# A change to a kernel

A Trainium2 kernel in raw Bass. Each change is traced through the code before it is run; then its result is given, and at the end why.

## The inputs

From the reference program:

~~~python
kernel_name = 'mk_xattn_ffn_d1_seqx_r4_9cdcb7'
~~~

The reference program's inputs, by name, type and shape:

~~~text
x: float32 [16, 128, 1024]
ctx_4096: float32 [16, 128, 1024]
L0_ffn_gate_codes: int32 [2752, 1024]
L0_ffn_gate_scales: float32 [2752, 16]
L0_ffn_up_codes: int32 [2752, 1024]
L0_ffn_up_scales: float32 [2752, 16]
L0_ffn_down_codes: int32 [1024, 2752]
L0_ffn_down_scales: float32 [1024, 43]
~~~

## The kernel

This version passes the check below. Parts that the changes do not touch are left out, as marked.

~~~python
from contextlib import ExitStack
import concourse.bass as bass
from concourse import mybir
F32 = mybir.dt.float32
F32R = mybir.dt.float32r
I32 = mybir.dt.int32
BF16 = mybir.dt.bfloat16
ALU = mybir.AluOpType
ACT = mybir.ActivationFunctionType
AX = mybir.AxisListType
P = 128
HEADS = 8
BLOCK = 64
EPS = 1e-5
WIDE = 512
XS = 4
LR = 4
# ... lines 18 to 26 left out
        self.slot, self.round = j % 2, p * (XS // 2) + j // 2
class Steps:
    def __init__(self, sem):
        self.sem, self.base, self.local = sem, 0, 0
# ... lines 31 to 34 left out
    def enter(self, p, per, first=0):
        start = self.base + self.local - first * per
        self.base, self.local, self.start, self.per = p * per + start, 0, start, per
    def leave(self, end):
        assert self.local == self.per, (self.local, self.per)
        self.base, self.local = self.start + end * self.per, 0
def wait(eng, sem, value):
    if not (isinstance(value, int) and value <= 0):
        eng.wait_ge(sem, value)
def xattn_ffn(nc, x, ctx, gu_codes, gu_scales, d_codes, d_scales, out):
    B, C, N = x.shape
    T = B * C
    GU = gu_codes.shape[0]
    KT = d_codes.shape[0]
    HT = N // P
    TB = T // WIDE
    TT = T // P
    HALF = P // 2
    QT = WIDE // P
    FULL = KT - 1
    ITEM = HT * P
# ... lines 56 to 58 left out
    x1_dram = nc.dram_tensor("x1_scratch", (B, P, N), F32).ap()
    wd_dram = nc.dram_tensor("wd_scratch", (KT, P, N), F32).ap()
    inter_dram = nc.dram_tensor("inter_scratch", (TT, P, KT, P), F32).ap()
    with ExitStack() as st:
        def sb(name, shape, dt):
            return st.enter_context(nc.sbuf_tensor(name, shape, dt))
        def sem(name):
            return st.enter_context(nc.semaphore(name))
        with nc.sbuf_tensor("early1", [P, 2 * HT * T], F32) as early1, nc.sbuf_tensor("early2", [P, 8 * ITEM], F32) as early2:
            pass
        R1 = sb("R1", [P, 2 * HT * T], F32R)
        R2 = sb("R2", [P, 8 * ITEM], F32R)
        F = sb("F", [P, 15 * N], F32)
# ... lines 72 to 93 left out
        banks = [st.enter_context(nc.psum_tensor(f"bank{i}", [P, 2, WIDE], F32)) for i in range(4)]
        xh, xl = [R1[:, :].rearrange("p (b q t n) -> p b q t n", b=TB, q=2, t=HT)[:, :, q] for q in range(2)]
        wgu = R2[:, :].rearrange("p (s q g n) -> p s q g n", s=2, q=2, g=2)
        def f(i, n=1):
            return F[:, i * N:(i + n) * N]
# ... lines 99 to 110 left out
        pCtxT, pAttn, pX2T = [banks[i][:, :, :].rearrange("p a n -> p (a n)") for i in (0, 2, 3)]
        pRdenT, pExpkT = pAttn, pCtxT
        pDen = banks[1][:, 0, 0:HT * HEADS]
        pKV = banks[1][:, 1, 0:P]
        SLICES = B // XS
        SL = N // SLICES
        assert 4 * N <= 2 * HT * WIDE and 7 * 2 * SL + SL <= 4 * ITEM
        at0 = 3 * 2 * HT * WIDE
        fcodes = early1[:, at0:at0 + 2 * N].bitcast(I32).rearrange("p (i n) -> p i n", i=2)
        fscales = early1[:, at0 + 2 * N:at0 + 4 * N].rearrange("p (i n) -> p i n", i=2)
# ... lines 121 to 143 stand in the diff
        x1_free = [sem(f"x1_free{s}") for s in range(2)]
        veps_ready, veps2_ready = sem("veps_ready"), sem("veps2_ready")
        mv_ready, rstd_ready, nmr_ready = sem("mv_ready"), sem("rstd_ready"), sem("nmr_ready")
        mv2_ready, rstd2_ready, nmr2_ready = sem("mv2_ready"), sem("rstd2_ready"), sem("nmr2_ready")
# ... lines 148 to 161 left out
        w_ready, wh_ready, wl_ready = sem("w_ready"), sem("wh_ready"), sem("wl_ready")
        wd_stored = [sem(f"wd_stored{s}") for s in range(2)]
        gate_done, up_done, silu_ready = sem("gate_done"), sem("up_done"), sem("silu_ready")
# ... lines 165 to 185 stand in the diff
            return Batch(p, k - d)
        def mixer(engine, turn, stages):
            for k in range(XS):
                turn(0, k)
            with engine.Fori(0, LOOPS) as p:
                for k in range(XS, 2 * XS):
                    turn(p, k)
            for k in range(XS, XS + stages - 1):
                turn(LOOPS, k)
        def tokens_of(v, b):
            cols = slice(b.xslot * P, (b.xslot + 1) * P)
            if isinstance(b.n, int):
                return v[:, b.xround, :, cols]
# ... lines 199 to 206 left out
        def _(sp):
            def load_codes(slot, src):
                sp.dma_start(codes[slot], src).then_inc(codes_in[slot], 16)
            def load_scales(slot, src):
                sp.dma_start(scales[slot], src.unsqueeze(1).to_broadcast([2, BLOCK, ITEM])).then_inc(scales_in[slot], 16)
            def at(a, i):
                return a[i] if isinstance(i, int) else a[bass.ds(i, 1)].rearrange("o p n -> (o p) n")
            def load_item(n, slot, cod, scl, i):
                wait(sp, code7_ready, n - 1)
                load_codes(slot, at(cod, i))
                wait(sp, w_ready, n - 1)
                load_scales(slot, at(scl, i))
            def load_x(b):
                sp.dma_start(xs[b.xslot], at(x, b.n)).then_inc(x_in[b.xslot], 16)
            def load_ctx(b):
                sp.dma_start(cs[b.slot], at(ctx, b.n)).then_inc(ctx_in[b.slot], 16)
# ... lines 223 to 238 left out
            for i in range(2):
                sp.dma_start(fscales[:, i, :], gu_scales[i].unsqueeze(1).to_broadcast([2, BLOCK, ITEM])).then_inc(fscales_in, 16)
# ... lines 241 to 252 left out
            def store_block(c, tb, rows=None):
                s = tb % 2
                sp.wait_ge(blocks_done, c * TB + tb + 1 + TB)
                if rows is None:
                    dst = inter_dram[tb * QT:(tb + 1) * QT, :, bass.ds(c, 1), :].rearrange("q p o n -> p (q o) n")
                    sp.dma_start(dst, inter[s].rearrange("p (q n) -> p q n", q=QT)).then_inc(inter_stored[s], 16)
                    return
                for a in range(2):
                    dst = inter_dram[tb * QT:(tb + 1) * QT, a * HALF:(a + 1) * HALF, c, :].rearrange("q p n -> p q n")
                    sp.dma_start(dst, inter[s][0:HALF, :].rearrange("p (q n) -> p q n", q=QT)).then_inc(inter_stored[s], 16)
            def store_wd(c, par):
                sp.wait_ge(w_ready, c * 3 + 3)
                sp.dma_start(at(wd_dram, c), w[par]).then_inc(wd_stored[par], 16)
            with sp.Fori(0, PAIRS) as p:
                for j in range(2):
# ... lines 268 to 271 left out
                    store_block(c, 0)
                    load_item(n + 3, 1 - j, d_codes, d_scales, c + 1)
                    store_block(c, 1)
# ... lines 275 to 360 stand in the diff
            m = [own.mark(nc.gpsimd.memset(a, v)) for a, v in
                 ((ident[:, :], 0.0), (headmask[:, :], 1.0), (headsel[:, :], 1.0), (halfneg[:, :], -0.5), (one[:, :], 1.0), (eps[:, :], EPS))]
            pool.wait_ge(pool_step, m[-1])
            nc.gpsimd.affine_select(out=ident[:, :], in_=ident[:, :], compare_op=ALU.not_equal, fill=1.0, base=0,
                                    pattern=[[-1, P]], channel_multiplier=1).then_inc(consts_ready, 1)
            D = P // HEADS
            for a, cols in ((headmask[:, :].rearrange("p (h d) -> p h d", h=HEADS), D), (headsel[:, :].unsqueeze(2), 1)):
                k = own.mark(nc.gpsimd.affine_select(out=a, in_=a, compare_op=ALU.is_ge, fill=0.0, base=0,
                                                     pattern=[[-D, HEADS], [0, cols]], channel_multiplier=1))
                pool.wait_ge(pool_step, k)
                nc.gpsimd.affine_select(out=a, in_=a, compare_op=ALU.is_ge, fill=0.0, base=D - 1,
                                        pattern=[[D, HEADS], [0, cols]], channel_multiplier=-1).then_inc(consts_ready, 1)
            def inverse_root(mv_ready, n, dst, mid, src, mid_ready, ready):
                pool.wait_ge(mv_ready, n + 1)
                nc.gpsimd.tensor_tensor(mid, src, eps[:, :], ALU.add).then_inc(mid_ready, 1)
                pool.wait_ge(mid_ready, n + 1)
                nc.gpsimd.tensor_tensor(dst, mid, halfneg[:, :], ALU.pow).then_inc(ready, 1)
            def mixer_turn(p, k):
                a, b, c = batch(p, k, 0), batch(p, k, 3), batch(p, k, 1)
                g, j = slice_at(p, k)
                if a:
                    wait(pool, expq_ready, a.n)
                    inverse_root(mv_ready, a.n, rstd[:, :], veps[:, :], mv[:, 1:2], veps_ready, rstd_ready)
                if g is not None and j == XS - 1:
                    pool.wait_ge(fmerged, g * 6 + 6)
                    wait(pool, fwh_ready, g)
                    nc.gpsimd.tensor_tensor(fw, fhigh, flow, ALU.add).then_inc(fsum_ready, 1)
                if b:
                    wait(pool, x2_ready, b.n)
# ... lines 390 to 394 left out
                if j == 0 and not (isinstance(p, int) and p * XS + k == 0):
                    h = p + k // XS - 1
                    pool.wait_ge(fwh_ready, h + 1)
                    nc.gpsimd.tensor_tensor(columns(wgu[:, 0, 1], h), fw, columns(wgu[:, 0, 0], h).bitcast(F32),
                                            ALU.subtract).then_inc(fwl_ready, 1)
                if c:
                    pool.wait_ge(rden_ready, c.n + 1)
                    wait(pool, rden_turned, c.n)
                    nc.gpsimd.tensor_tensor(rdenw.rearrange("p (t d) -> p t d", d=D),
                                            rden[:, :].unsqueeze(2).to_broadcast([P, HT * HEADS, D]),
# ... lines 405 to 410 stand in the diff
                if q < LR:
                    wait(act, lines_merged, (n - 1) * 6 + [4, 4, 5, 6][q])
                else:
# ... lines 414 to 419 left out
        def _(act):
            def hi_of(n, s, c, g, par):
                act.wait_ge(w_ready, n + 1)
                wait(act, up_done, (c - 1) * TB)
                nc.scalar.activation(wgu[:, par, 0, g], w[s], ACT.Copy).then_inc(wh_ready, 1)
            def flines_of(g, qs):
# ... lines 426 to 429 left out
                for q in qs:
                    wait(act, fmerged, (g - 1) * 6 + [4, 4, 5, 6][q] if q < LR else g * 6 + [1, 1, 2, 3][q - LR])
                    slope, offset = LINES[q]
                    nc.scalar.activation(flines[q % LR], fcode7, ACT.Copy, bias=offset, scale=slope).then_inc(fline_ready, 1)
            def mixer_turn(p, k):
                a, b, c = batch(p, k, 0), batch(p, k, 3), batch(p, k, 2)
                g, j = slice_at(p, k)
                if a:
                    act.wait_ge(nmr_ready, a.n + 1)
                    wait(act, attn_done, a.n - 1)
                    nc.scalar.activation(expq[a.slot], xs[a.xslot], ACT.Exp, bias=nmr[:, :], scale=rstd[:, :]).then_inc(expq_ready, 1)
                    act.wait_ge(kmax_ready, a.n + 1)
                    wait(act, expk_turned, a.n)
                    wait(act, rksum_ready, a.n)
# ... lines 444 to 464 left out
            def silu_of(c, tb):
                act.wait_ge(gate_done, c * TB + tb + 1)
                act.wait_ge(blocks_done, c * TB + tb - 1 + TB)
                nc.scalar.activation(silu[tb % 2], banks[tb][:, 0, :], ACT.Silu).then_inc(silu_ready, 1)
# ... lines 469 to 490 left out
            c = FULL - 1
# ... lines 492 to 494 left out
            hi_of(NI - 2, 1, FULL, 0, 1)
# ... lines 496 to 499 left out
            def last_block(tb):
                s = tb % 2
                act.wait_ge(gate_done, FULL * TB + tb + 1)
                act.wait_ge(blocks_done, FULL * TB + tb - 1 + TB)
# ... lines 504 to 546 stand in the diff
            def after(token):
                dve.wait_ge(dve_step, token)
            for i in range(TB):
                nc.vector.memset(credit[:, i:i + 1], 0.0).then_inc(blocks_done, 1)
            for s in range(2):
                nc.vector.memset(credit[:, TB + s:TB + s + 1], 0.0).then_inc(x1_free[s], 16)
            def centre(s, uses):
                dve.wait_ge(codes_in[s], uses)
                nc.vector.tensor_scalar(code7[s], codes[s], CENTRE, None, ALU.subtract).then_inc(code7_ready, 1)
            def merge(n, s, uses, middle=None, w_free=None):
                at = lambda q: lines[q % LR]
                vt = nc.vector
                dve.wait_ge(line_ready, n * 8 + 2)
                vt.scalar_tensor_tensor(low, at(0), 0.0, at(1), ALU.min, ALU.min).then_inc(lines_merged, 1)
                for q in (2, 3):
                    dve.wait_ge(line_ready, n * 8 + q + 1)
                    dve.wait_ge(lines_merged, n * 6 + q - 1)
                    vt.tensor_tensor(low, low, at(q), ALU.min).then_inc(lines_merged, 1)
# ... lines 565 to 567 left out
                vt.tensor_tensor(high, at(4), at(5), ALU.max).then_inc(lines_merged, 1)
                for q in (6, 7):
                    dve.wait_ge(line_ready, n * 8 + q + 1)
                    dve.wait_ge(lines_merged, n * 6 + q - 2)
                    vt.tensor_tensor(high, high, at(q), ALU.max).then_inc(lines_merged, 1)
# ... lines 573 to 576 left out
                dve.wait_ge(scales_in[s], uses)
                vt.tensor_tensor(w[s], w[s], scales[s], ALU.mult).then_inc(w_ready, 1)
            def lo_of(m, s, g, par):
                dve.wait_ge(wh_ready, m + 1)
                nc.vector.tensor_tensor(wgu[:, par, 1, g], w[s], wgu[:, par, 0, g].bitcast(F32), ALU.subtract).then_inc(wl_ready, 1)
# ... lines 582 to 589 left out
            def fmerge(g, j, i):
                if g is None or j not in (1, 2):
                    return
                dst, op = (flow, ALU.min) if j == 1 else (fhigh, ALU.max)
# ... lines 594 to 651 left out
            def chunk_pair(p):
                for j in range(2):
                    c = p * 2 + j
                    n = p * 6 + 2 + 3 * j
                    def uses(i):
# ... lines 657 to 686 left out
            lo_of(2 * FULL, 1, 0, 1)
            block_out(c, 1)
            merge(NI - 1, 0, loads(NI - 1), None, (wd_stored[0], 16 * (FULL // 2 + 1)))
            block_out(c, 2)
            block_out(c, 3)
            def last_block(tb):
                s = tb % 2
# ... lines 694 to 749 stand in the diff
                for t in range(HT):
                    i = pe.transpose(dst[:, t * P:(t + 1) * P], src[:, t * P:(t + 1) * P], ident[:, :])
                return i
            def mixer_turn(p, k):
                a, b, c = [batch(p, k, i) for i in range(3)]
                if a:
                    pe.wait_ge(ctx_in[a.slot], (a.round + 1) * 16)
                    wait(pe, expkT_ready, a.n)
                    turn_tiles(pCtxT, cs[a.slot]).then_inc(ctx_turned, 1)
                if b:
                    pe.wait_ge(rdenw_ready, b.n + 1)
                    wait(pe, x1_ready, b.n)
                    turn_tiles(pRdenT, rdenw).then_inc(rden_turned, 1)
                if a:
                    pe.wait_ge(expq_ready, a.n + 1)
                    wait(pe, rden_ready, a.n)
# ... lines 766 to 779 left out
                if a:
                    pe.wait_ge(expkT_ready, a.n + 1)
                    wait(pe, kvs_ready, a.n)
# ... lines 783 to 792 left out
            def products(dst, par, g, tb):
                for t in range(HT):
                    hi, lo = (wgu[:, par, q, g, t * P:(t + 1) * P] for q in range(2))
# ... lines 796 to 799 left out
            def gate(c, par, tb):
                pe.wait_ge(blocks_done, c * TB + tb + 1)
                if tb == 0:
                    pe.wait_ge(wl_ready, c * 2 + 1)
                products(banks[tb][:, 0, :], par, 0, tb).then_inc(gate_done, 1)
            def up(c, par, tb):
                if tb == 0:
                    pe.wait_ge(wl_ready, c * 2 + 2)
                products(banks[tb][:, 1, :], par, 1, tb).then_inc(up_done, 1)
# ... lines 809 to 823 left out
            with pe.Fori(0, PAIRS) as p:
                for j in range(2):
                    chunk(p * 2 + (1 + j), 1 - j)
            for tb in range(TB):
# ... lines 828 to 873 stand in the diff
    import concourse.bacc as bacc
    from concourse.bass_utils import run_bass_kernel_spmd as run
    x, ctx = np.ascontiguousarray(x), np.ascontiguousarray(ctx_4096)
    I, H = L0_ffn_gate_codes.shape
    full, half = I // P, I % P
    def turned(codes, scales, a, b):
        c = np.asarray(codes)[a:b].T.reshape(H // P, P, b - a).transpose(1, 0, 2)
        s = np.asarray(scales)[a:b].T.reshape(H // P, 2, b - a).transpose(1, 0, 2)
# ... lines 882 to 892 left out
    dc, ds = np.asarray(L0_ffn_down_codes).T, np.asarray(L0_ffn_down_scales).T
# ... lines 894 to 906 left out
~~~

## The check

Each version is built for the chip and then run in the instruction-level simulator with its race detector on. The run must end, and the outputs must be finite and agree with the reference within bounds. A version can fail by a data race, a semaphore race, a deadlock, NaN or inf, wrong values, a read of memory that it has not written, or a refusal by the build. The simulator fills memory that was never written with NaN and refuses most reads of bytes that still belong to an earlier tile.

## Change 1, to the kernel above

~~~diff
--- before.py
+++ after.py
@@ -121,23 +121,35 @@
         small = [early2[:, 4 * ITEM + i * 2 * SL:4 * ITEM + (i + 1) * 2 * SL].rearrange("p (i n) -> p i n", i=2) for i in range(7)]
         flines, flow, fhigh, fw = small[0:LR], small[LR], small[LR + 1], small[LR + 2]
         fcode7 = early2[:, 4 * ITEM + 14 * SL:4 * ITEM + 15 * SL].bitcast(BF16).rearrange("p (i n) -> p i n", i=2)
-        HW = KT * WIDE
-        IT = KT * P
-        wdh, wdl = [R1[:, 0:2 * HW].rearrange("p (k q n) -> p k q n", k=KT, q=2)[:, :, q] for q in range(2)]
-        WB = 2 * HT * WIDE // (2 * WIDE)
-        ih = [R2[:, 0:IT], R1[:, 2 * HW:2 * HW + IT]]
-        il = [R1[:, 2 * HW + IT:2 * HW + 2 * IT], R1[:, 2 * HW + 2 * IT:2 * HW + 3 * IT]]
-        FS = 15
-        rest = [IT, IT + WIDE, 5 * ITEM, 5 * ITEM + WIDE, 7 * ITEM, 7 * ITEM + WIDE, 4 * ITEM]
-        stage = [F[:, k * WIDE:(k + 1) * WIDE] for k in range(FS)] + \
-                [R2[:, a:a + WIDE].bitcast(F32) for a in rest]
-        it = [F[:, FS * WIDE + s * IT:FS * WIDE + (s + 1) * IT] for s in range(2)]
-        free = FS * WIDE + 2 * IT
-        xo = [F[:, free + s * WIDE:free + (s + 1) * WIDE] for s in range(2)]
-        yo = [F[:, free + (2 + s) * WIDE:free + (3 + s) * WIDE] for s in range(2)]
-        assert 2 * HW + 3 * IT <= 2 * HT * T and IT + 2 * WIDE <= 4 * ITEM and FS + len(rest) == KT
-        assert free >= 13 * N and free + 4 * WIDE <= 15 * N and IT <= 4 * ITEM
-        GROUPS = [(0, 4), (4, 8), (8, 12), (12, FS), (FS, FS + 2), (FS + 2, FS + 4), (FS + 4, FS + 6), (FS + 6, KT)]
+        NR = FULL // 4
+        NM = TT // 2
+        NG = NR * NM
+        KW = 4 * NR
+        assert FULL == KW + 1 and KT == KW + 2 and NM >= 8 and 2 * NM * N == HT * T
+        HALF_X = HT * T
+        yacc = early1[:, HALF_X:].rearrange("p (m t n) -> p m t n", m=NM, t=2)
+        wform = [[R1[:, (2 * i + q) * N:(2 * i + q + 1) * N].rearrange("p (k n) -> p k n", k=2) for q in range(2)] for i in range(7)]
+        sform = [R1[:, (14 + q) * N:(15 + q) * N] for q in range(2)]
+        AB = 6 * P
+        aform = [[R2[:, (2 * b + q) * AB:(2 * b + q + 1) * AB] for q in range(2)] for b in range(2)]
+        restw = [[R2[:, 4 * AB + (2 * k + q) * N:4 * AB + (2 * k + q + 1) * N] for q in range(2)] for k in range(2)]
+        resti = R2[:, 4 * AB + 4 * N:4 * AB + 4 * N + 6 * P].rearrange("p (t k n) -> p t k n", t=2, k=3)
+        assert 16 * N == HALF_X and 4 * AB + 4 * N + 6 * P <= 8 * ITEM and 4 * AB <= 4 * ITEM
+        stage = [f(0), f(1)]
+        base = f(2, 4).rearrange("p (k n) -> p k n", k=4)
+        B21, B22, B11, B12 = [base[:, k:k + 2, h * WIDE:(h + 1) * WIDE] for k in (0, 2) for h in range(2)]
+        T1, T2, T3, T4 = [f(6 + i).rearrange("p (k n) -> p k n", k=2) for i in range(4)]
+        wsource = [B11, B21, T3, T2, B22, T1, T4]
+        BK = 2 * P
+        blocks = [[stage[b][:, i * BK:(i + 1) * BK] for i in range(4)] for b in range(2)]
+        stemp = f(10)
+        S1, S2, S3, S4 = [stemp[:, i * BK:(i + 1) * BK] for i in range(4)]
+        snap_a, snap_q, snap_u2, snap_u4 = [F[:, 11 * N + i * WIDE:11 * N + (i + 1) * WIDE] for i in range(4)]
+        restw_in_f = [f(13), f(14)]
+        irest = [f(13 + b)[:, 0:4 * P].rearrange("p (t k n) -> p t k n", t=2, k=2) for b in range(2)]
+        bankX = [banks[0][:, 1, :], banks[1][:, 0, :]]
+        bankW, bankQ, bankY, bankV, bankZ = banks[1][:, 1, :], banks[2][:, 1, :], banks[3][:, 1, :], banks[0][:, 0, :], banks[2][:, 0, :]
+        POOL_SLOTS = (4, 6)
         consts_ready = sem("consts_ready")
         x_in = [sem(f"x_in{s}") for s in range(XS)]
         ctx_in = [sem(f"ctx_in{s}") for s in range(2)]
@@ -165,21 +177,24 @@
         blocks_done = sem("blocks_done")
         up_copied = sem("up_copied")
         inter_stored = [sem(f"inter_stored{s}") for s in range(2)]
-        stage_in = [sem(f"stage_in{g}") for g in range(len(GROUPS))]
-        wdh_ready, wdl_ready = sem("wdh_ready"), sem("wdl_ready")
-        inter_in = [sem(f"inter_in{s}") for s in range(2)]
-        late_in = [sem(f"late_in{s}") for s in range(2)]
-        x1_in = [sem(f"x1_in{s}") for s in range(2)]
-        ih_ready, il_ready = sem("ih_ready"), sem("il_ready")
-        ih_first, il_first = sem("ih_first"), sem("il_first")
-        down_step, y_ready = sem("down_step"), sem("y_ready")
-        y_stored = [sem(f"y_stored{s}") for s in range(2)]
+        stage_in = [sem(f"stage_in{b}") for b in range(2)]
+        base_in, restw_in = sem("base_in"), sem("restw_in")
+        irest_in = [sem(f"irest_in{b}") for b in range(2)]
+        y_in = [sem(f"y_in{m}") for m in range(NM)]
+        ha_ready, la_ready, hs_ready, ls_ready = sem("ha_ready"), sem("la_ready"), sem("hs_ready"), sem("ls_ready")
+        s_step, s_ready, t_ready = sem("s_step"), sem("s_ready"), sem("t_ready")
+        hw_ready, lw_ready, lwp_ready = sem("hw_ready"), sem("lw_ready"), sem("lwp_ready")
+        hrw_ready, lrw_ready, hr_ready, lr_ready = sem("hrw_ready"), sem("lrw_ready"), sem("hr_ready"), sem("lr_ready")
+        product_done, rest_done, z_done = sem("product_done"), sem("rest_done"), sem("z_done")
+        a_ready, q_ready, u2_ready, u4_ready = sem("a_ready"), sem("q_ready"), sem("u2_ready"), sem("u4_ready")
+        a_added, q_added, u2_added, u4_added = sem("a_added"), sem("q_added"), sem("u2_added"), sem("u4_added")
+        y11_done, y12_done, y21_done, y22_done, z_added = [sem(n) for n in ("y11_done", "y12_done", "y21_done", "y22_done", "z_added")]
+        y_stored = sem("y_stored")
         dve_step = sem("dve_step")
         pool_step = sem("pool_step")
         NCONST = 3
         LOOPS = B // XS - 1
         PAIRS = FULL // 2
-        TILES = 2 * TT
         def batch(p, k, d):
             if isinstance(p, int) and not 0 <= p * XS + k - d < B:
                 return None
@@ -275,86 +290,81 @@
                     load_item(n + 4, j, gu_codes, gu_scales, c * 2 + 4)
                     store_block(c, 2)
                     store_block(c, 3)
-            def load_stage(half, g):
-                a, b = GROUPS[g]
-                src = wd_dram[a:b, :, half * WIDE:(half + 1) * WIDE].rearrange("k p n -> p k n")
-                if a < FS:
-                    dst = F[:, a * WIDE:b * WIDE].rearrange("p (k n) -> p k n", n=WIDE)
-                else:
-                    r = rest[a - FS]
-                    dst = R2[:, r:r + (b - a) * WIDE].bitcast(F32).rearrange("p (k n) -> p k n", n=WIDE)
-                sp.dma_start(dst, src).then_inc(stage_in[g], 16)
-            def load_tile(t, slot, half, cols=(0, KT)):
-                g = t + half * TT
-                wait(sp, il_ready, g - 1)
-                a, b = cols
-                dst = it[slot][:, a * P:b * P].rearrange("p (k n) -> p k n", n=P)
-                src = inter_dram[t] if isinstance(t, int) else \
-                    inter_dram[bass.ds(t, 1)].rearrange("o p k n -> (o p) k n")
-                sp.dma_start(dst, src[:, a:b, :]).then_inc(inter_in[slot], 16)
+            def load_stage(g):
+                r, m = g // NM, g % NM
+                for q in range(2):
+                    sp.wait_ge(inter_stored[q], 32 * (4 * r + 4))
+                wait(sp, la_ready, g - 1)
+                sp.dma_start(stage[g % 2].rearrange("p (t k n) -> p t k n", t=2, k=4),
+                             inter_dram[2 * m:2 * m + 2, :, 4 * r:4 * r + 4, :].rearrange("t p k n -> p t k n")).then_inc(stage_in[g % 2], 16)
+            def load_base(r):
+                for q in range(2):
+                    sp.wait_ge(wd_stored[q], 16 * (2 * r + 2))
+                wait(sp, lw_ready, 5 * r)
+                wait(sp, lwp_ready, 2 * r)
+                wait(sp, t_ready, 4 * r)
+                sp.dma_start(base, wd_dram[4 * r:4 * r + 4].rearrange("k p n -> p k n")).then_inc(base_in, 16)
+            def load_y(m):
+                sp.dma_start(yacc[:, m], x1_dram[2 * m:2 * m + 2].rearrange("t p n -> p t n")).then_inc(y_in[m], 16)
             c = FULL - 1
             load_item(NI - 1, 0, d_codes, d_scales, KT - 1)
             store_wd(c, c % 2)
             store_block(c, 0)
             store_block(c, 1)
             sp.wait_ge(code7_ready, NI)
-            sp.wait_ge(wd_stored[0], 16 * (FULL // 2 + 1))
-            sp.wait_ge(wd_stored[1], 16 * (FULL // 2))
-            load_stage(0, 0)
+            load_stage(0)
+            load_stage(1)
             sp.wait_ge(w_ready, NI)
             sp.dma_start(wd_dram[KT - 1], w[0]).then_inc(wd_stored[0], 16)
-            load_stage(0, 1)
+            load_base(0)
             store_block(c, 2)
-            load_stage(0, 2)
-            sp.wait_ge(wd_stored[0], 16 * (FULL // 2 + 2))
-            for s in range(2):
-                sp.wait_ge(inter_stored[s], 16 * 2 * FS)
-            load_tile(0, 0, 0, (0, FS))
             store_block(c, 3)
-            load_stage(0, 3)
             store_block(FULL, 0, HALF)
-            load_tile(1, 1, 0, (0, FS))
             store_block(FULL, 1, HALF)
-            sp.wait_ge(up_done, FULL * TB)
-            load_stage(0, 4)
-            load_stage(0, 5)
+            sp.wait_ge(gate_done, FULL * TB + 3)
+            for m in range(NM // 2):
+                load_y(m)
             store_block(FULL, 2, HALF)
-            load_stage(0, 6)
+            sp.wait_ge(gate_done, FULL * TB + 4)
+            for m in range(NM // 2, NM):
+                load_y(m)
             store_block(FULL, 3, HALF)
-            sp.wait_ge(gate_done, TB * KT)
-            load_stage(0, 7)
-            for s in range(2):
-                sp.wait_ge(inter_stored[s], 16 * (2 * FULL + 4))
-            for t in range(2):
-                sp.dma_start(it[t][:, FS * P:].rearrange("p (k n) -> p k n", n=P),
-                             inter_dram[t, :, FS:, :]).then_inc(late_in[t], 16)
-            def load_x1(t, slot, half):
-                sp.dma_start(xo[slot], at(x1_dram, t)[:, half * WIDE:(half + 1) * WIDE]).then_inc(x1_in[slot], 16)
-            def store_y(t, slot, half):
-                sp.wait_ge(y_ready, t + half * TT + 1)
-                sp.dma_start(at(out, t)[:, half * WIDE:(half + 1) * WIDE], yo[slot]).then_inc(y_stored[slot], 16)
-            def tile_pair(q, half):
-                for s in range(2):
-                    t = q * 2 + s
-                    load_tile(t, s, half)
-                    store_y(t - 2, s, half)
-                    load_x1(t, s, half)
-            for half in range(2):
-                for t in range(2):
-                    if half:
-                        load_tile(t, t, half)
-                        store_y(TT - 2 + t, t, half - 1)
-                    load_x1(t, t, half)
-                tile_pair(1, half)
-                if half == 0:
-                    for g in range(len(GROUPS)):
-                        load_stage(1, g)
-                with sp.Fori(2, TT // 2) as q:
-                    tile_pair(q, half)
-            for s in range(2):
-                store_y(TT - 2 + s, s, 1)
-            for s in range(2):
-                sp.wait_ge(y_stored[s], 16 * TT)
+            def load_irest(m):
+                wait(sp, lr_ready, m - 1)
+                sp.dma_start(irest[m % 2], inter_dram[2 * m:2 * m + 2, :, KW:KT, :].rearrange("t p k n -> p t k n")).then_inc(irest_in[m % 2], 16)
+            def store_y(m, t):
+                sp.dma_start(at(out, 2 * m + t), yacc[:, m, t]).then_inc(y_stored, 16)
+            def store_pair(m):
+                g = NG - NM + m
+                sp.wait_ge(y22_done, g + 1)
+                sp.wait_ge(y21_done, g + 1)
+                store_y(m, 1)
+                sp.wait_ge(y11_done, g + 1)
+                sp.wait_ge(y12_done, g + 1)
+                store_y(m, 0)
+            for g in range(NG):
+                r, m = g // NM, g % NM
+                if g + 2 < NG:
+                    load_stage(g + 2)
+                if m == 2 and r + 1 < NR:
+                    load_base(r + 1)
+                if r == NR - 2 and m == 3:
+                    for q in range(2):
+                        sp.wait_ge(inter_stored[q], 16 * (2 * FULL + 4))
+                    sp.wait_ge(wd_stored[0], 16 * (FULL // 2 + 2))
+                    for k in range(2):
+                        sp.dma_start(restw_in_f[k], wd_dram[KW + k]).then_inc(restw_in, 16)
+                if r == NR - 2 and m == 6:
+                    sp.wait_ge(lrw_ready, 2)
+                    load_irest(0)
+                    load_irest(1)
+                if r == NR - 1:
+                    if m + 2 < NM:
+                        load_irest(m + 2)
+                    if m:
+                        store_pair(m - 1)
+            store_pair(NM - 1)
+            sp.wait_ge(y_stored, 16 * TT)
         @block.gpsimd
         def _(pool):
             own = Steps(pool_step)
@@ -405,6 +415,35 @@
                                             one[:, :].unsqueeze(2).to_broadcast([P, HT * HEADS, D]),
                                             ALU.mult).then_inc(rdenw_ready, 1)
             mixer(pool, mixer_turn, 4)
+            def add(out, term):
+                return nc.gpsimd.tensor_tensor(out, out, term, ALU.add)
+            def add_u4(g):
+                pool.wait_ge(u4_ready, g + 1)
+                add(yacc[:, g % NM, 0, WIDE:], snap_u4).then_inc(u4_added, 1)
+            def lo_w(r, i):
+                pool.wait_ge(hw_ready, 7 * r + i + 1)
+                nc.gpsimd.tensor_tensor(wform[i][1], wsource[i], wform[i][0].bitcast(F32), ALU.subtract).then_inc(lwp_ready, 1)
+            for i in POOL_SLOTS:
+                lo_w(0, i)
+            for g in range(NG):
+                r, m = g // NM, g % NM
+                if g:
+                    add_u4(g - 1)
+                if m == 0 and r:
+                    for i in POOL_SLOTS:
+                        lo_w(r, i)
+                if r == 0:
+                    pool.wait_ge(y_in[m], 16)
+                pool.wait_ge(a_ready, g + 1)
+                add(yacc[:, m, 0, 0:WIDE], snap_a).then_inc(a_added, 1)
+                pool.wait_ge(q_ready, g + 1)
+                if r == NR - 1:
+                    pool.wait_ge(z_added, m + 1)
+                add(yacc[:, m, 1, :].rearrange("p (h n) -> p h n", h=2), snap_q.unsqueeze(1).to_broadcast([P, 2, WIDE])).then_inc(q_added, 1)
+                pool.wait_ge(u2_ready, g + 1)
+                pool.wait_ge(q_added, g + 1)
+                add(yacc[:, m, 1, 0:WIDE], snap_u2).then_inc(u2_added, 1)
+            add_u4(NG - 1)
         def lines_of(act, n, s, middle=None):
             act.wait_ge(code7_ready, n + 1)
             for q in range(8):
@@ -504,43 +543,73 @@
                 nc.scalar.activation(silu[s][0:HALF, :], banks[tb][0:HALF, 0, :], ACT.Silu).then_inc(silu_ready, 1)
                 act.wait_ge(inter_stored[s], 16 * (2 * FULL + 2 * (tb // 2)))
                 nc.scalar.copy(inter[s][0:HALF, :], banks[tb][HALF:P, 0, :]).then_inc(up_copied, 1)
-            def split_weights(half, a=0, b=KT):
-                for k in range(a, b):
-                    for g, (start, _) in enumerate(GROUPS):
-                        if start == k:
-                            act.wait_ge(stage_in[g], 16 * (half + 1))
-                    if half:
-                        act.wait_ge(down_step, KT * (TT - 1) + k + 1)
-                    nc.scalar.copy(wdh[:, k, :], stage[k]).then_inc(wdh_ready, 1)
-            def split_tile(g, slot, uses):
-                act.wait_ge(inter_in[slot], uses)
-                wait(act, down_step, (g - 1) * KT)
-                nc.scalar.copy(ih[slot], it[slot]).then_inc(ih_ready, 1)
+            def hi_a(g):
+                act.wait_ge(stage_in[g % 2], 16 * (g // 2 + 1))
+                wait(act, product_done, 7 * (g - 1))
+                nc.scalar.copy(aform[g % 2][0], stage[g % 2][:, 0:AB]).then_inc(ha_ready, 1)
+            def hi_s(g):
+                act.wait_ge(s_ready, g + 1)
+                wait(act, product_done, 7 * (g - 1) + 6)
+                nc.scalar.copy(sform[0], stemp).then_inc(hs_ready, 1)
+            T_ORDER = {5: 1, 2: 2, 3: 3, 6: 4}
+            def hi_w(r, i):
+                act.wait_ge(base_in, 16 * (r + 1))
+                if i in T_ORDER:
+                    act.wait_ge(t_ready, 4 * r + T_ORDER[i])
+                if r:
+                    act.wait_ge(product_done, 7 * (r * NM - 1) + i + 1)
+                nc.scalar.copy(wform[i][0], wsource[i]).then_inc(hw_ready, 1)
+            def hi_rest(m):
+                act.wait_ge(irest_in[m % 2], 16 * (m // 2 + 1))
+                wait(act, rest_done, m)
+                nc.scalar.copy(resti[:, :, 0:2, :], irest[m % 2]).then_inc(hr_ready, 1)
+            def snapshot(dst, bank, step, g, freed, ready):
+                act.wait_ge(product_done, 7 * g + step)
+                wait(act, freed, g)
+                nc.scalar.copy(dst, bank).then_inc(ready, 1)
+            act.wait_ge(up_done, FULL * TB)
+            hi_a(0)
             last_block(0)
-            split_weights(0, 0, WB // 2)
+            for i in range(4):
+                hi_w(0, i)
             last_block(1)
-            split_weights(0, WB // 2, WB + WB // 2)
+            for i in range(4, 7):
+                hi_w(0, i)
+            hi_s(0)
             last_block(2)
-            act.wait_ge(inter_in[0], 16)
-            act.wait_ge(up_done, FULL * TB)
-            nc.scalar.copy(ih[0][:, 0:FS * P], it[0][:, 0:FS * P]).then_inc(ih_first, 1)
             last_block(3)
-            split_weights(0, WB + WB // 2, FS)
-            act.wait_ge(inter_in[1], 16)
-            nc.scalar.copy(ih[1][:, 0:FS * P], it[1][:, 0:FS * P]).then_inc(ih_first, 1)
-            split_weights(0, FS, KT)
-            for t in range(2):
-                act.wait_ge(late_in[t], 16)
-                nc.scalar.copy(ih[t][:, FS * P:], it[t][:, FS * P:]).then_inc(ih_ready, 1)
-            for half in range(2):
-                g0, u0 = half * TT, 16 * half * TT // 2
-                if half:
-                    split_tile(g0, 0, u0 + 16)
-                    split_weights(half)
-                    split_tile(g0 + 1, 1, u0 + 16)
-                with act.Fori(0, TT // 2 - 1) as q:
-                    for s in range(2):
-                        split_tile(q * 2 + (g0 + 2 + s), s, q * 16 + (u0 + 32))
+            act.wait_ge(wd_stored[0], 16 * (FULL // 2 + 2))
+            act.wait_ge(wd_stored[1], 16 * (FULL // 2))
+            for g in range(NG):
+                r, m = g // NM, g % NM
+                turn = m == NM - 1 and r + 1 < NR
+                x = bankX[g % 2]
+                if r == NR - 1 and m + 1 < NM:
+                    hi_rest(m + 1)
+                snapshot(snap_a, x, 1, g, a_added, a_ready)
+                if turn:
+                    hi_w(r + 1, 0)
+                if g + 1 < NG:
+                    hi_a(g + 1)
+                if turn:
+                    hi_w(r + 1, 1)
+                snapshot(snap_q, bankQ, 3, g, q_added, q_ready)
+                snapshot(snap_u2, x, 4, g, u2_added, u2_ready)
+                if turn:
+                    for i in (2, 3, 4):
+                        hi_w(r + 1, i)
+                if g + 1 < NG:
+                    hi_s(g + 1)
+                snapshot(snap_u4, x, 6, g, u4_added, u4_ready)
+                if turn:
+                    for i in (5, 6):
+                        hi_w(r + 1, i)
+                if r == NR - 2 and m == 5:
+                    for k in range(2):
+                        act.wait_ge(restw_in, 32)
+                        nc.scalar.copy(restw[k][0], restw_in_f[k]).then_inc(hrw_ready, 1)
+                if r == NR - 2 and m == NM - 1:
+                    hi_rest(0)
         @block.vector
         def _(dve):
             own = Steps(dve_step)
@@ -694,56 +763,100 @@
                 dve.wait_ge(silu_ready, FULL * TB + tb + 1)
                 dve.wait_ge(up_copied, tb + 1)
                 nc.vector.tensor_tensor(inter[s][0:HALF, :], inter[s][0:HALF, :], silu[s][0:HALF, :], ALU.mult).then_inc(blocks_done, 1)
-            def split_weights(half, a=0, b=KT):
-                for k in range(a, b):
-                    dve.wait_ge(wdh_ready, half * KT + k + 1)
-                    nc.vector.tensor_tensor(wdl[:, k, :], stage[k], wdh[:, k, :].bitcast(F32), ALU.subtract).then_inc(wdl_ready, 1)
-            def lo_of_tile(slot, a=0, b=FULL):
-                cols = slice(a * P, b * P)
-                return nc.vector.tensor_tensor(il[slot][:, cols], it[slot][:, cols], ih[slot].bitcast(F32)[:, cols], ALU.subtract)
-            def lo_last(slot):
-                h = ih[slot].bitcast(F32)
-                nc.vector.tensor_tensor(ih[slot][HALF:P, FULL * P:], it[slot][HALF:P, FULL * P:], h[HALF:P, FULL * P:],
-                                        ALU.subtract).then_inc(il_ready, 1)
-            def split_tile(g, slot):
-                dve.wait_ge(ih_ready, g + 1)
-                lo_of_tile(slot)
-                lo_last(slot)
-            def tile_out(g, slot, uses):
-                dve.wait_ge(down_step, (g + 1) * KT)
-                dve.wait_ge(x1_in[slot], uses)
-                wait(dve, y_stored[slot], uses - 16)
-                nc.vector.tensor_tensor(yo[slot], xo[slot], banks[slot][:, 0, :], ALU.add).then_inc(y_ready, 1)
-            for tb, (a, b) in enumerate(((0, WB // 2), (WB // 2, WB + WB // 2), (0, 0), (WB + WB // 2, FS))):
-                last_block(tb)
-                split_weights(0, a, b)
-            for t in range(2):
-                dve.wait_ge(ih_first, t + 1)
-                lo_of_tile(t, 0, FS).then_inc(il_first, 1)
-            split_weights(0, FS, KT)
-            for half in range(2):
-                g0 = half * TT
-                if half:
-                    split_tile(g0, 0)
-                    split_weights(half)
-                    tile_out(g0 - 1, 1, 16 * (TT // 2))
-                    split_tile(g0 + 1, 1)
-                else:
-                    for t in range(2):
-                        dve.wait_ge(ih_ready, t + 1)
-                        lo_of_tile(t, FS)
-                        lo_last(t)
-                tile_out(g0, 0, 16 * (half * TT // 2 + 1))
-                split_tile(g0 + 2, 0)
-                tile_out(g0 + 1, 1, 16 * (half * TT // 2 + 1))
-                with dve.Fori(0, TT // 2 - 2) as q:
-                    for s in range(2):
-                        g = q * 2 + (g0 + 3 + s)
-                        split_tile(g, 1 - s)
-                        tile_out(g - 1, s, q * 16 + 16 * (half * TT // 2 + 2))
-                split_tile(g0 + TT - 1, 1)
-                tile_out(g0 + TT - 2, 0, 16 * (half + 1) * TT // 2)
-            tile_out(TILES - 1, 1, 16 * TT)
+            def sub(out, x, y):
+                return nc.vector.tensor_tensor(out, x, y, ALU.subtract)
+            def s_forms(g):
+                b12, b11, b22, b21 = blocks[g % 2]
+                dve.wait_ge(stage_in[g % 2], 16 * (g // 2 + 1))
+                wait(dve, ls_ready, g)
+                nc.vector.tensor_tensor(S1, b21, b22, ALU.add).then_inc(s_step, 1)
+                sub(S3, b11, b21)
+                dve.wait_ge(s_step, 2 * g + 1)
+                sub(S2, S1, b11).then_inc(s_step, 1)
+                dve.wait_ge(s_step, 2 * g + 2)
+                sub(S4, b12, S2).then_inc(s_ready, 1)
+            def lo_a(g):
+                dve.wait_ge(ha_ready, g + 1)
+                sub(aform[g % 2][1], stage[g % 2][:, 0:AB], aform[g % 2][0].bitcast(F32)).then_inc(la_ready, 1)
+            def lo_s(g):
+                dve.wait_ge(hs_ready, g + 1)
+                sub(sform[1], stemp, sform[0].bitcast(F32)).then_inc(ls_ready, 1)
+            def t_form(r, i):
+                dve.wait_ge(base_in, 16 * (r + 1))
+                if i == 3:
+                    wait(dve, lwp_ready, 2 * r)
+                if i == 2:
+                    dve.wait_ge(t_ready, 4 * r + 1)
+                if i == 3:
+                    dve.wait_ge(t_ready, 4 * r + 3)
+                out, x, y = [(T1, B12, B11), (T3, B22, B12), (T2, B22, T1), (T4, B21, T2)][i]
+                sub(out, x, y).then_inc(t_ready, 1)
+            def lo_w(r, i):
+                dve.wait_ge(hw_ready, 7 * r + i + 1)
+                sub(wform[i][1], wsource[i], wform[i][0].bitcast(F32)).then_inc(lw_ready, 1)
+            def lo_rest(m):
+                dve.wait_ge(hr_ready, m + 1)
+                src = irest[m % 2]
+                sub(resti[:, :, 2, :], src[:, :, 0, :], resti[:, :, 0, :].bitcast(F32))
+                low_half = resti[HALF:P, :, 1, :]
+                sub(low_half, src[HALF:P, :, 1, :], low_half.bitcast(F32)).then_inc(lr_ready, 1)
+            def gather(out, bank, step, g, added, done):
+                dve.wait_ge(product_done, 7 * g + step)
+                dve.wait_ge(added, g + 1)
+                nc.vector.tensor_tensor(out, bank, out, ALU.add).then_inc(done, 1)
+            def y11(g):
+                gather(yacc[:, g % NM, 0, 0:WIDE], bankW, 2, g, a_added, y11_done)
+            def late_sums(g):
+                y = yacc[:, g % NM]
+                gather(y[:, 1, 0:WIDE], bankV, 7, g, u2_added, y21_done)
+                gather(y[:, 1, WIDE:], bankX[g % 2], 6, g, q_added, y22_done)
+                gather(y[:, 0, WIDE:], bankY, 5, g, u4_added, y12_done)
+            for i in range(4):
+                t_form(0, i)
+            s_forms(0)
+            lo_a(0)
+            last_block(0)
+            for i in range(4):
+                lo_w(0, i)
+            last_block(1)
+            lo_w(0, 5)
+            lo_s(0)
+            last_block(2)
+            last_block(3)
+            for g in range(NG):
+                r, m = g // NM, g % NM
+                turn = m == NM - 1 and r + 1 < NR
+                if g:
+                    lo_s(g)
+                if m == 0 and r:
+                    lo_w(r, 3)
+                    lo_w(r, 5)
+                if g:
+                    late_sums(g - 1)
+                if r == NR - 1:
+                    y22 = yacc[:, m, 1, WIDE:]
+                    dve.wait_ge(z_done, m + 1)
+                    nc.vector.tensor_tensor(y22, bankZ, y22, ALU.add).then_inc(z_added, 1)
+                if turn:
+                    lo_w(r + 1, 0)
+                if g + 1 < NG:
+                    s_forms(g + 1)
+                    lo_a(g + 1)
+                if r == NR - 1 and m + 1 < NM:
+                    lo_rest(m + 1)
+                y11(g)
+                if r + 1 < NR and 3 <= m < 7:
+                    t_form(r + 1, m - 3)
+                if turn:
+                    lo_w(r + 1, 1)
+                    lo_w(r + 1, 2)
+                if r == NR - 2 and m == 5:
+                    for k in range(2):
+                        dve.wait_ge(hrw_ready, k + 1)
+                        sub(restw[k][1], restw_in_f[k], restw[k][0].bitcast(F32)).then_inc(lrw_ready, 1)
+                if r == NR - 2 and m == NM - 1:
+                    lo_rest(0)
+            late_sums(NG - 1)
         @block.tensor
         def _(pe):
             def turn_tiles(dst, src):
@@ -828,46 +941,68 @@
                 pe.wait_ge(blocks_done, FULL * TB + tb + 1)
                 pe.wait_ge(wl_ready, GU)
                 products(banks[tb][:, 0, :], 1, 0, tb).then_inc(gate_done, 1)
-            def tile(g, slot, half, first=False, k0=0):
-                pe.wait_ge(il_ready, g + 1)
-                wait(pe, y_ready, g - 1)
-                dst = banks[slot][:, 0, :]
-                for k in range(k0, KT):
-                    if first:
-                        pe.wait_ge(wdl_ready, half * KT + k + 1)
-                    h, l = (v[slot][:, k * P:(k + 1) * P] for v in (ih, il))
-                    if k < FULL:
-                        pe.matmul(dst, h, wdh[:, k, :], start=(k == 0), stop=False)
-                        pe.matmul(dst, h, wdl[:, k, :], start=False, stop=False)
-                        i = pe.matmul(dst, l, wdh[:, k, :], start=False, stop=False)
+            DVE_SLOTS = [i for i in range(7) if i not in POOL_SLOTS]
+            def product(g, i, dst, stationary, start, onto=False):
+                r, m = g // NM, g % NM
+                if m == 0:
+                    if i in POOL_SLOTS:
+                        pe.wait_ge(lwp_ready, 2 * r + POOL_SLOTS.index(i) + 1)
                     else:
-                        pe.matmul(dst, h, wdh[:, k, :], start=False, stop=False)
-                        i = pe.matmul(dst, h, wdl[:, k, :], start=False, stop=True)
-                    i.then_inc(down_step, k0 + 1 if k == k0 else 1)
-            def first_part(t):
-                dst, h, l = banks[t][:, 0, :], ih[t], il[t]
-                pe.wait_ge(blocks_done, FULL * TB + TB + t + 1)
-                pe.wait_ge(ih_first, t + 1)
-                for k in range(FS):
-                    if t == 0:
-                        pe.wait_ge(wdl_ready, k + 1)
-                    pe.matmul(dst, h[:, k * P:(k + 1) * P], wdh[:, k, :], start=(k == 0), stop=False)
-                    pe.matmul(dst, h[:, k * P:(k + 1) * P], wdl[:, k, :], start=False, stop=False)
-                pe.wait_ge(il_first, t + 1)
-                for k in range(FS):
-                    pe.matmul(dst, l[:, k * P:(k + 1) * P], wdh[:, k, :], start=False, stop=False)
-            for t in range(2):
-                first_part(t)
-            for t in range(2):
-                tile(t, t, 0, t == 0, FS)
-            for half in range(2):
-                g0 = half * TT
-                if half:
-                    tile(g0, 0, half, True)
-                    tile(g0 + 1, 1, half)
-                with pe.Fori(0, TT // 2 - 1) as q:
-                    for s in range(2):
-                        tile(q * 2 + (g0 + 2 + s), s, half)
+                        pe.wait_ge(lw_ready, 5 * r + DVE_SLOTS.index(i) + 1)
+                wh, wl = wform[i]
+                for k in range(2):
+                    h, l = (v[:, k * P:(k + 1) * P] for v in stationary)
+                    pe.matmul(dst, h, wh[:, k, :], start=start and k == 0, stop=False, skip_group_check=onto)
+                    pe.matmul(dst, h, wl[:, k, :], start=False, stop=False, skip_group_check=onto)
+                    last = pe.matmul(dst, l, wh[:, k, :], start=False, stop=k == 1, skip_group_check=onto)
+                last.then_inc(product_done, 1)
+            def rest(dst, t, h, stop):
+                cols = slice(h * WIDE, (h + 1) * WIDE)
+                hi, both, lo = (resti[:, t, i, :] for i in range(3))
+                pe.matmul(dst, hi, restw[0][0][:, cols], start=True, stop=False)
+                pe.matmul(dst, hi, restw[0][1][:, cols], start=False, stop=False)
+                pe.matmul(dst, lo, restw[0][0][:, cols], start=False, stop=False)
+                pe.matmul(dst, both, restw[1][0][:, cols], start=False, stop=False)
+                return pe.matmul(dst, both, restw[1][1][:, cols], start=False, stop=stop)
+            for g in range(NG):
+                r, m = g // NM, g % NM
+                x = bankX[g % 2]
+                a12, a11, a22 = [[aform[g % 2][q][:, i * BK:(i + 1) * BK] for q in range(2)] for i in range(3)]
+                s1, s2, s3, s4 = [[sform[q][:, i * BK:(i + 1) * BK] for q in range(2)] for i in range(4)]
+                fresh = r < NR - 1
+                if not fresh:
+                    pe.wait_ge(lrw_ready, 2)
+                    pe.wait_ge(lr_ready, m + 1)
+                    pe.wait_ge(up_copied, TB)
+                    wait(pe, z_added, m)
+                    rest(bankZ, 1, 1, True).then_inc(z_done, 1)
+                    pe.wait_ge(y11_done, g)
+                    rest(bankW, 0, 0, False)
+                    pe.wait_ge(y21_done, g)
+                    rest(bankV, 1, 0, False)
+                    pe.wait_ge(y12_done, g)
+                    rest(bankY, 0, 1, False).then_inc(rest_done, 1)
+                pe.wait_ge(la_ready, g + 1)
+                if g == 1:
+                    pe.wait_ge(up_copied, 2)
+                wait(pe, y22_done, g - 1)
+                wait(pe, u4_ready, g - 1)
+                product(g, 0, x, a11, True)
+                wait(pe, y11_done, g)
+                product(g, 1, bankW, a12, fresh)
+                pe.wait_ge(ls_ready, g + 1)
+                wait(pe, q_ready, g)
+                product(g, 2, bankQ, s3, True)
+                pe.wait_ge(a_ready, g + 1)
+                product(g, 3, x, s2, False, True)
+                wait(pe, y12_done, g)
+                product(g, 4, bankY, s4, fresh)
+                pe.wait_ge(u2_ready, g + 1)
+                product(g, 5, x, s1, False, True)
+                if g == 0:
+                    pe.wait_ge(up_copied, 1)
+                wait(pe, y21_done, g)
+                product(g, 6, bankV, a22, fresh)
 def kernel(x, ctx_4096, L0_ffn_gate_codes, L0_ffn_gate_scales, L0_ffn_up_codes, L0_ffn_up_scales,
            L0_ffn_down_codes, L0_ffn_down_scales):
     import numpy as np
~~~

### Trace

1. Hunks.
- H1: new views `yacc` (early1, upper half), `wform`/`sform` (R1), `aform`/`restw`/`resti` (R2), `stage`, `base`, T1..T4, `stemp`, snaps, `irest` (F); banks X, W, Q, Y, V, Z.
- H2: new semaphores.
- H3 (SP): `load_stage`, `load_base`, `load_y`, rest loads, stores.
- H4 (Pool): `lo_w` for slots 4 and 6, adds into `yacc`.
- H5 (ACT): hi copies, snapshots.
- H6 (DVE): S and T forms, lo parts, gathers.
- H7 (PE): seven products per group, rest matmuls.

2. Sizes. `FS + len(rest) == KT` gives KT=22, FULL=21, NR=5, KW=20. `16 * N == HALF_X` with TB=4 gives T=2048, N=1024, HT=8, TT=16, NM=8, NG=40. R2 use: 3072+4096+768=7936 ≤ 8192. `wform` and `sform` fill R1[0:16N]; `yacc` takes [16N:32N], provided early1 shares R1's address, as the passing `fcodes` assumes.

3. Algebra. With rows t and contraction k, `stage` blocks are (t0,k01),(t0,k23),(t1,k01),(t1,k23), named b12, b11, b22, b21. So A11 carries k23, which matches B11 = `base[:, 2:4, 0:WIDE]`. B21 is k01, first half. Winograd:
- X=P1=A11·B11, W=P2=A12·B21, Q=S3·T3=P7.
- X+=S2·T2 gives U2. Y=S4·B22=P3. X+=S1·T1 gives U4.
- V=A22·T4 with T4=B21−T2, the negated form.
- Y11=P1+P2, Y12=U4+P3, Y21=Q+U2+V, Y22=Q+U4.
All four match. `AB` = 6P covers a12, a11, a22.

4. PSUM. Each `banks[i][:, a, :]` is 512 fp32, one bank. X0=b0.1, X1=b1.0, W=b1.1, Q=b2.1, Y=b3.1, V=b0.0, Z=b2.0 are distinct, so a `start=True` clears no other group's bits.
- Do ACT and DVE read X(g) together? Both `snapshot(snap_u4, x, 6, ...)` and the y22 `gather` wait `product_done` 7g+6. The Trainium skill, "PSUM — Partial Sum Buffer", says reads by two engines on one bank collide.
- DVE runs `late_sums(g)` after `lo_s(g+1)`, which waits `hs_ready` g+2. ACT issues `hi_s(g+1)` before `snapshot(snap_u4)` of g, so this orders nothing.
- The y21 gather waits `product_done` 7g+7 and `u2_added` g+1. The y22 gather waits `q_added` g+1. Pool's `q_added` and `u2_added` for g precede `add_u4(g)`. None implies `u4_ready` g+1.
- The y12 gather, which waits `u4_added`, comes after y22.
- The two reads of X are unordered. In time, the snapshot needs step 6 and `u4_added` g; DVE needs step 7, one product later. A copy of 512 elements is shorter than six matmuls, but ACT first does `hi_s(g+1)` of 1024 elements, also waiting on 7g+6, so overlap is plausible. Read against read; whether the detector flags it is not stated.

5. Same-engine hazards in `yacc`.
- Pool `q_added` then `u2_added`: `pool.wait_ge(q_added, g + 1)` closes it.
- Round r+1 Pool add to `yacc[:, m, 0, 0:WIDE]` against DVE `y11` at g−8: `a_ready` g+1 follows product 0 of g, after PE waited `y11_done` g−1 at the previous group. Closed.
- Y22: PE waits `y22_done` g−1 before product 0. Closed.
- The z add at r=4 writes y22 after g−8's gather on DVE. `z_done` follows PE's waits `y22_done` from earlier groups. Closed; Pool's earlier q add is covered via the gather.
- `add_u4(g)` against y12 of g−8: PE waited `y12_done` g. Closed.

6. `s_forms`. `sub(S3, ...)` has no increment of its own; `s_ready` comes on the later S4 of the same in-order queue. S overwrite waits `ls_ready` g, which implies `hi_s(g-1)`. `stage` reload waits `la_ready` g−1; `lo_a` follows `s_forms` on DVE. Closed by queue order.

7. F reuse at the transition. `load_stage(0)` writes f(0) after `code7_ready` NI; `load_base(0)` writes f(2..5) after `w_ready` NI; T forms write f(6..9). Which of codes, lines, `w`, `inter`, `silu` sit there is in lines left out. The old code bounded `free >= 13 * N`, suggesting live data up to 13N, and `act.wait_ge(wd_stored[0], ...)` before the snapshots places `w` at f(11), f(12). `lo_of` reading `w` precedes through `wl_ready`. `stemp` f(10) follows `stage_in`, and its prior owner is not printed. The old `it[0]` covered 7.5N to 10.25N early, `it[1]` to 13N after only `il_ready`-free waits, so these regions were free.

8. R1 reuse. `hi_w(0, 0..3)` writes R1[0:8N], which is xh/xl of tb 0,1 only if per-tb size is 2·8·512=8N. So tb0=[0,8N), tb1=[8N,16N). `last_block(0)` waits gate tb0, `last_block(1)` gate tb1; `hi_w` 4..6 and `hi_s` follow it. `load_y` m 0..3 covers tb2 after `gate_done` +3; m 4..7 after +4. Closed. `hi_a(0)` writes R2[0:768], par 0, after `up_done` FULL·TB. `restw` in par 1 is written much later.

9. Banks at g=0. X0=b0.1 was last read by `block_out(c,0)`; W=b1.1, Q, Y similarly; PE's last gates waited `blocks_done` FULL·TB+tb+1, which with TB credits covers block (c, tb). V=b0.0 waits `up_copied` 1, after the silu on ACT. X1 waits `up_copied` 2; Z waits TB.

10. Deadlock at the start. DVE `t_form(0,0)` needs `base_in`; SP `load_base(0)` precedes `store_block(c, 2)` and needs only `w_ready` NI. ACT `hi_a(0)`, then `last_block(0)`; DVE `last_block(0)` follows. `lo_w(0,5)` is the fifth `lw_ready`; PE slot 5 index 4 waits 5. Pool waits `hw_ready` 5, 7. No cycle.

11. Turn, g=7. DVE `lo_w(1,0)` needs `hi_w(1,0)`, needing product 50. Fine. `hi_a(8)`, `hi_w(1,1)`; `hi_w(1,4)` needs 54, which needs `y12_done` 7, done earlier on DVE. `hi_s(8)` needs 55, after `u2_ready`. `hi_w(1,6)` needs 56. At g=8 Pool does `add_u4(7)` then `lo_w`. DVE `lo_w(1,3)`, `lo_w(1,5)`. `lw_ready` order 0,1,2,3,5 matches. `t_form(r+1, 0)` overwrites T1: `base_in` implies `lw_ready` 5(r+1) and `lwp_ready`. Closed.

12. Last round. PE at g waits `y12_done` g; DVE `late_sums(g-1)` precedes the z add. `hi_rest(m+1)` waits `rest_done` m+1, then snapshot. `lo_s(g)` needs `hi_s(g)` from the previous trip. Fine. SP `load_irest(m+2)` waits `lr_ready` m+1: irest[m%2] is read by `lo_rest(m)`, the (m+1)th increment. Closed. `store_pair`: y21 follows `u2_added`, y12 follows `u4_added`. Closed.

13. Semaphores. `load_stage` waits `inter_stored` 32(4r+4): two stores per chunk per slot, 128 at r=0. An intermediate value, yet stores to one slot are serialised by compute waits in lines left out. `restw_in` is waited at 32 only. `stage_in`, `base_in`, `irest_in` have one DMA in flight. About 40 new semaphores against the 256 on the core, of which some are reserved.

14. Legality. Gathers take one PSUM input. Pool touches SBUF only. `irest` last chunk is fully written by both halves. `skip_group_check` permits re-opening X after a mid read; PE waits `a_ready` and `u2_ready` first. X rewrite at g+2 waits `y22_done` and `u4_ready` g+1.

15. Weighing. Arithmetic, counts and cycles close. The open point is step 4: ACT's `snap_u4` read and DVE's y22 read of bank X have no ordering semaphore, whereas every other bank has a single reader engine. A bank conflict between reads is the fault met first, at g=0, if the detector judges unordered bank accesses. The forecast is a data race, with a pass the alternative.

Verdict before the run: it fails with a data race (chance of passing: 42 in 100).

### Result

The version failed with a data race.

~~~text
PsumBankConflict: PSUM bank conflict (core 0): DVE READ(bank0) and the earlier Activation READ(bank0) both use PSUM bank 1, partitions 0-31, and nothing orders them: the earlier instruction is Activation instruction #788 and engine DVE is only synchronized with Activation instructions through #787.
Prior Instruction I-2023 : ACT TensorCopy wait:S[product_done]>=6 out=[dt.float32@F_set+12800:[[15360, 128], [1, 512]]] in=[dt.float32@bank0_set+512:[[1024, 128], [1, 512]]]  update:S[u4_ready]++1
Current Instruction I-4018 : DVE TensorTensor wait:S[q_added]>=1 out=[dt.float32@early1_set+17920:[[32768, 128], [1, 512]]] in=[dt.float32@bank0_set+512:[[1024, 128], [1, 512]], dt.float32@early1_set+17920:[[32768, 128], [1, 512]]] op=AluOpType.add  update:S[y22_done]++1
~~~

## Trying a fix

Step 4 found this fault. ACT #788, I-2023, is `snapshot(snap_u4, x, 6, ...)` at g=0, and DVE I-4018 is the y22 gather of `late_sums`; both read bank 1. A repair must make DVE wait for `u4_ready` g+1 before that gather.

~~~diff
--- before.py
+++ after.py
@@ -810,4 +810,5 @@
                 y = yacc[:, g % NM]
                 gather(y[:, 1, 0:WIDE], bankV, 7, g, u2_added, y21_done)
+                dve.wait_ge(u4_ready, g + 1)
                 gather(y[:, 1, WIDE:], bankX[g % 2], 6, g, q_added, y22_done)
                 gather(y[:, 0, WIDE:], bankY, 5, g, u4_added, y12_done)
~~~

`u4_ready` reaches g+1 only when ACT has finished reading X of group g, so DVE's read follows it in every group. No new cycle arises: the y12 gather, next in the queue, already waits `u4_added` g+1, which needs the same snapshot. Later rounds and the rest products have not yet run under the detector, and a hidden fault there is the main risk; their waits and counts close on paper. Chance of passing: 82 in 100.

The patched version passed the check.

The check confirms the cure: no read of X by DVE now precedes the ACT snapshot of its group. The chain behind the new wait is also free of deadlock, and no second fault showed in later groups or the rest products. The patch gives up only the overlap of those two reads and keeps the whole change. The new wait is not the only repair, though the section above says that one must make DVE wait for `u4_ready`: by the code, placing the y12 gather before the y22 gather would order the reads too, through its wait on `u4_added`. That order was not run. The patched version was not run on a chip.

## Why change 1 failed

The deciding rule comes from the Trainium skill, "PSUM — Partial Sum Buffer": two engines on one bank and quadrant at once collide, reads against reads included. Before the change only DVE read the banks in this phase, in `tile_out`; ACT's last reads of them were in `last_block`.

The chip is at risk too: where the reads overlap, that page reports status 1004 and wrong data. Overlap on a chip is not run.

The trace in hindsight. Step 4 decided it, naming both readers and the missing `u4_ready` order. The result settles its doubt: unordered reads are flagged.

False:
- Step 2, "`16 * N == HALF_X` with TB=4 gives T=2048, N=1024, HT=8": with `HT = N // P`, N cancels and only T=2048 follows. N=1024 follows from the old assert `free >= 13 * N and free + 4 * WIDE <= 15 * N`, where `free` is 13312.
- Step 4, "The two reads of X are unordered", holds at g=0 but not for every g. At the end of rounds 0 to 3, `lo_w(r, 5)` before `late_sums(g - 1)` waits on `hi_w(r, 5)`, which ACT issues after that snapshot; at m=5 of round `NR - 2` the wait on `hrw_ready` does the same.
- Step 7, "The old `it[0]` covered 7.5N to 10.25N early, `it[1]` to 13N": the early loads filled only 15·128 elements of each, 7.5N to 9.375N and 10.25N to 12.125N. They followed waits on `code7_ready`, `w_ready`, `wd_stored`, `inter_stored` and `blocks_done`, so they do not show that these regions were free any earlier.
- Step 8, "xh/xl of tb 0,1 only if per-tb size is 2·8·512=8N": at 8N per block, R1[0:8N] is tb 0 alone, as the next sentence of the step has it. "`restw` in par 1": `restw` starts at 4·AB = 3072, so `restw[0][0]` lies in par 0, below 4·ITEM = 4096.
- Step 10, `load_base(0)` "needs only `w_ready` NI": it also waits on `wd_stored`, and SP first passes `store_block(c, 0)`, `store_block(c, 1)` and two `load_stage` calls with their own waits.
- Step 15, "every other bank has a single reader engine": V (b0.0) and Z (b2.0), for example, also have ACT reads in `last_block` before DVE's y21 gather and z add, ordered through `up_copied`.

Steps 2, 7, 8, 9 and 13 rested on left-out lines; step 14 guessed at `skip_group_check`. The patched version cleared these in the simulator only.

To carry over. When a change lets two engines access one PSUM bank in the same quadrant, even if both only read, check that the later access waits, directly or through a chain, until the earlier one has completed. The wait may be on the earlier access's own semaphore or on that of a later compute instruction in the same engine's in-order queue, as with `hrw_ready` here. A common wait on the matmul's semaphore orders neither read against the other.
